# A change to a kernel

A Trainium2 kernel in Tile for eight cores. Each change is traced through the code before it is run; then its result is given, and at the end why.

## The inputs

From the reference program:

~~~python
kernel_name = 'mk_adj_resnorm_d4_adj_r2_6e0825'
~~~

The reference program's inputs, by name, type and shape, before any split over the cores:

~~~text
x: bfloat16 [8, 1024, 64]
adj: bfloat16 [1024, 1024]
L0_gnn_H: bfloat16 [1024, 64]
L0_gnn_W: bfloat16 [64, 64]
L0_gnn_W_ind: bfloat16 [64, 64]
L0_gnn_a_node: bfloat16 [64]
L0_gnn_a_gn: bfloat16 [64]
L0_gnn_a_ge: bfloat16 [64]
L0_gnn_fcW: bfloat16 [64, 128]
L0_gnn_fcb: bfloat16 [128]
L0_gnn_av: bfloat16 [128]
L1_gnn_Wh: bfloat16 [8, 64, 128]
L1_gnn_bh: bfloat16 [8, 128]
L1_gnn_W_out: bfloat16 [1024, 64]
L1_gnn_b_out: bfloat16 [64]
L2_gnn_intervention_value: bfloat16 [1, 64]
L2_gnn_W1: bfloat16 [64, 128]
L2_gnn_b1: bfloat16 [64]
L2_gnn_W2: bfloat16 [64, 64]
L2_gnn_b2: bfloat16 [64]
L3_gnn_W: bfloat16 [64, 64]
L3_gnn_a: bfloat16 [128]
~~~

## The kernel

This version passes the check below. Parts that the changes do not touch are left out, as marked.

~~~python
import numpy as np
import ml_dtypes
import concourse.bass as bass
import concourse.tile as tile
from concourse import mybir
F32 = mybir.dt.float32
BF = mybir.dt.bfloat16
ACT = mybir.ActivationFunctionType
ALU = mybir.AluOpType
AX = mybir.AxisListType
_N_CORES = 8
_GROUPS = [list(range(8))]
_SLOTS = 12
_NEG = -1.0e30
def input_shard_spec():
    return {"x": (("core_a", "core_b", "hbm"), None, None)}
def _windows():
    w = (1.0 + np.arange(1024)) ** -0.5
    w = w / w.mean()
    p = np.clip(0.00390625 * w[:, None] * w[None, :], 0.0, 1.0)
    np.fill_diagonal(p, 1.0)
    pg = np.stack([1.0 - np.prod(1.0 - p[g * 64:(g + 1) * 64], axis=0) for g in range(16)])
    mean = np.cumsum(pg.reshape(16, 8, 128).sum(2), 1)
    sd = np.sqrt(np.cumsum((pg * (1 - pg)).reshape(16, 8, 128).sum(2), 1))
    nbg = np.ceil((mean[:, -1] + 4.0 * sd[:, -1]) / 128).astype(int)
    lo = np.concatenate([np.zeros((16, 1)), np.floor(mean[:, :-1] - 5.0 * sd[:, :-1])], 1).clip(0).astype(int)
    hi = np.minimum(np.ceil(mean + 5.0 * sd).astype(int), nbg[:, None] * 128)
    nb = np.maximum(nbg[0::2], nbg[1::2])
    top = hi[:, -1].copy()
    for t in range(1, 8):
        top[2 * t:2 * t + 2] = top[2 * t:2 * t + 2].max()
    hi[:, -1] = top
    wid = np.maximum((hi - lo)[0::2], (hi - lo)[1::2])
    lo = np.minimum(lo, top[:, None] - np.repeat(wid, 2, axis=0))
    off = np.concatenate([[0], np.cumsum(nb)]) * 128
    return ([int(v) for v in nb], [int(v) for v in nbg], lo.tolist(), wid.tolist(),
            [int(v) for v in top], [int(v) for v in off[:-1]], int(off[-1]))
_NB, _NBG, _LO, _WID, _TOP, _OFF, _SLT = _windows()
_WMAX = max(128, max(max(w) for w in _WID[:4]))
_OKN = 651
_ALL = 127.5
def _constants():
    idx = np.arange(128)
    tri = np.tile(np.triu(np.ones((64, 64), np.float32)), (2, 1))
    tris = np.triu(np.ones((128, 128), np.float32), 1)
    triu = np.triu(np.ones((128, 128), np.float32))
    cneg = np.zeros((128, 128), np.float32)
    for par in range(2):
        cneg[par * 64:par * 64 + 63, par * 64 + 63] = -1.0
    iota = np.tile(np.arange(256, dtype=np.float32), (128, 1))
    half = (idx[:, None] // 64 == np.arange(2)[None]).astype(np.float32)
    e63 = (idx[:, None] % 64 == 63).astype(np.float32)
    parts = dict(e63=e63, tri=tri, tris=tris, triu=triu, cneg=cneg, iota=iota, half=half,
                 pidx=idx[:, None].astype(np.float32))
    offs, cols, n = {}, [], 0
    for k, v in parts.items():
        offs[k] = (n, n + v.shape[1])
        cols.append(v)
        n += v.shape[1]
    return np.ascontiguousarray(np.concatenate(cols, 1)), offs
def kernel(tc, ins, outs):
    _emit(tc, ins, outs, None)
def _emit(tc, ins, outs, dbg):
    nc = tc.nc
    V, S, G, T = nc.vector, nc.scalar, nc.gpsimd, nc.tensor
    def mm(out, lhsT, rhs, start=True, stop=True):
        return T.matmul(out, lhsT, rhs, start=start, stop=stop, skip_group_check=True)
    from contextlib import ExitStack
    with ExitStack() as ctx:
        cp = ctx.enter_context(tc.sbuf_pool(name="consts", bufs=1))
        wp = ctx.enter_context(tc.sbuf_pool(name="work", bufs=1))
        rp = ctx.enter_context(tc.sbuf_pool(name="rot", bufs=2))
        pp = ctx.enter_context(tc.psum_pool(name="psum", bufs=1))
        def pa(name):
            return pp.tile([128, 1024], F32, name=name, tag="A", bufs=2)
        def pb(shape, name, dt=F32):
            return pp.tile(shape, dt, name=name, tag="B", bufs=3)
        def pc_(shape, name, dt=F32):
            return pp.tile(shape, dt, name=name, tag="C", bufs=1)
        home = {}
        def sb(shape, name, dt=BF, tag=None, pool=wp):
            tag = tag or name
            return home.setdefault(tag, pool).tile(shape, dt, name=name, tag=tag)
        def cb(shape, name, dt=BF, tag=None):
            return sb(shape, name, dt, tag, cp)
        S.preload_act_table_set("exp_and_others")
        cnp, coff = _constants()
        cst_d = nc.inline_tensor(cnp.astype(ml_dtypes.bfloat16), name="kconst")
        cst = cb([128, cnp.shape[1]], "cst")
        def cc(k, p0=0, p1=128):
            a, b = coff[k]
            return cst[p0:p1, a:b]
        def load(shape, name, src, eng=None, dt=BF):
            t_ = cb(shape, name, dt)
            (eng or nc.sync).dma_start(out=t_[:], in_=src)
            return t_
        col = lambda k: ins[k][:].rearrange("(p o) -> p o", o=1)
        row = lambda k: ins[k][:].rearrange("(o f) -> o f", o=1).to_broadcast([128, 64])
        eye = cb([128, 128], "eye")
        eye_d = nc.inline_tensor(np.eye(128).astype(ml_dtypes.bfloat16), name="keye")
        nc.sync.dma_start(out=eye[:], in_=eye_d[:, :])
        I128 = eye[:]
        I64 = eye[0:64, 0:64]
        xn = load([128, 8, 64], "xn", ins["x"][0, :, :].rearrange("(t p) f -> p t f", p=128))
        Hn = load([128, 8, 64], "Hn", ins["L0_gnn_H"][:, :].rearrange("(t p) f -> p t f", p=128))
        nc.sync.dma_start(out=cst[:], in_=cst_d[:, :])
        Wx = cb([64, 66], "Wx")
        nc.sync.dma_start(out=Wx[:, 0:64], in_=ins["L0_gnn_W"][:, :])
        avec = cb([64, 2], "avec")
        nc.sync.dma_start(out=avec[:, 0:1], in_=col("L0_gnn_a_node"))
        nc.sync.dma_start(out=avec[:, 1:2], in_=col("L0_gnn_a_gn"))
        age = load([128, 64], "age", row("L0_gnn_a_ge"))
        fcW = cb([128, 128], "fcW")
        nc.sync.dma_start(out=fcW[0:64, :], in_=ins["L0_gnn_fcW"][:, :])
        fca = cb([128, 2], "fca")
        nc.sync.dma_start(out=fca[:, 0:1], in_=col("L0_gnn_fcb"))
        nc.sync.dma_start(out=fca[:, 1:2], in_=col("L0_gnn_av"))
        Wind = load([64, 64], "Wind", ins["L0_gnn_W_ind"][:, :])
        adjN = cb([128, 8, 1024], "adjN")
        for t in range(2):
            nc.sync.dma_start(out=adjN[:, t * 4:t * 4 + 4, :],
                              in_=ins["adj"][t * 512:t * 512 + 512, :].rearrange("(t p) m -> p t m", p=128))
        lod = nc.inline_tensor(np.tile(np.concatenate([np.array(_LO, np.float32).T.reshape(-1),
                                                       np.repeat(np.array(_WID, np.float32), 2, axis=0).T.reshape(-1)])[None],
                                       (128, 1)), name="klo")
        lot = load([128, 256], "lot", lod[:, :], nc.gpsimd, F32)
        Wh = load([64, 8, 128], "Wh", ins["L1_gnn_Wh"][:, :, :].rearrange("h f d -> f h d"))
        bh = load([8, 128], "bh", ins["L1_gnn_bh"][:, :])
        Wo = load([128, 8, 64], "Wo", ins["L1_gnn_W_out"][:, :].rearrange("(h d) f -> d h f", d=128))
        nc.gpsimd.dma_start(out=fcW[64:128, :], in_=ins["L0_gnn_fcW"][:, :])
        adjT = cb([128, 8, 1024], "adjT")
        QQ = cb([128, 8, 2, 8, 64], "QQ")
        for mt in range(8):
            nc.sync.dma_start_transpose(out=adjT[:, mt, :], in_=ins["adj"][:, mt * 128:(mt + 1) * 128])
        rep_d = nc.inline_tensor(np.tile(np.eye(64), (1, 8)).astype(ml_dtypes.bfloat16), name="krep")
        for hf in range(2):
            r = slice(64 - hf * 64, 128 - hf * 64)
            nc.sync.dma_start(out=QQ[r, :, hf, :, :].rearrange("p t h j -> p t (h j)"),
                              in_=rep_d[:, :][:, None, :].to_broadcast([64, 8, 512]))
        bo = load([128, 64], "bo", row("L1_gnn_b_out"), nc.gpsimd)
        iv = load([64, 1], "iv", ins["L2_gnn_intervention_value"][0, :].rearrange("(p o) -> p o", o=1), nc.gpsimd)
        W1 = load([64, 128], "W1", ins["L2_gnn_W1"][:, :], nc.gpsimd)
        W2 = cb([64, 2, 64], "W2")
        nc.gpsimd.dma_start(out=W2[:, 0, :], in_=ins["L2_gnn_W2"][:, :])
        b1 = cb([128, 1], "b1")
        nc.gpsimd.dma_start(out=b1[0:64, :], in_=col("L2_gnn_b1"))
        nc.gpsimd.dma_start(out=b1[64:128, :], in_=col("L2_gnn_b1"))
        b2 = load([64, 1], "b2", col("L2_gnn_b2"), nc.gpsimd)
        b2B = load([128, 64], "b2B", row("L2_gnn_b2"), nc.gpsimd)
        W3 = load([64, 64], "W3", ins["L3_gnn_W"][:, :], nc.gpsimd)
        a3 = load([64, 2], "a3", ins["L3_gnn_a"][:].rearrange("(o p) -> p o", p=64), nc.gpsimd)
        ones = cb([128, 128], "ones")
        G.memset(ones[:], 1.0)
        okt = cb([128, _OKN], "okt")
        okn = [0]
        def okay(src, op, val, eng=None):
            sh = list(src.shape)
            n = int(np.prod(sh[1:]))
            o = okt[0:sh[0], okn[0]:okn[0] + n]
            if len(sh) == 3:
                o = o.rearrange("p (a b) -> p a b", a=sh[1])
            elif len(sh) == 4:
                o = o.rearrange("p (a b c) -> p a b c", a=sh[1], b=sh[2])
            (eng or G).tensor_scalar(o, src, val, None, op)
            okn[0] += n
        navc = cb([128, 1], "navc")
        V.tensor_scalar(navc[:], fca[:, 1:2], -1.0, None, ALU.mult)
        fcbf = cb([128, 1], "fcbf", F32)
        V.tensor_copy(fcbf[:], fca[:, 0:1])
        pidx4 = cb([128, 1], "pidx4", F32)
        V.tensor_scalar(pidx4[:], cc("pidx"), 4.0, None, ALU.add)
        eps = cb([128, 1], "eps", F32)
        V.memset(eps[:], 1e-5)
        def layernorm(pre, outs_, parts=2):
            n = 8 // parts
            for i in range(parts):
                c = slice(i * n, i * n + n)
                st = rp.tile([128, n, 6], F32, name="ln_st", tag="ln_st")
                ag = rp.tile([128, n, 2], F32, name="ln_ag", tag="ln_ag")
                for t in range(n):
                    V.bn_stats(st[:, t, :], pre[:, i * n + t, :])
                for t in range(n):
                    V.bn_aggr(ag[:, t, :], st[:, t, :])
                lnv = rp.tile([128, n], F32, name="ln_ln", tag="ln_ln")
                S.activation(lnv[:], ag[:, :, 1], ACT.Ln, bias=eps[:])
                rstd = rp.tile([128, n], F32, name="ln_rstd", tag="ln_rstd")
                S.activation(rstd[:], lnv[:], ACT.Exp, scale=-0.5)
                cent = rp.tile([128, n, 64], F32, name="ln_cent", tag="ln_cent")
                V.tensor_tensor(cent[:], pre[:, c, :], ag[:, :, 0:1].to_broadcast([128, n, 64]), ALU.subtract)
                for eng, o in outs_:
                    eng.tensor_tensor(o[:, c, :], cent[:], rstd[:, :, None].to_broadcast([128, n, 64]), ALU.mult)
        ps = pb([64, 1024], "ps_xT", BF)
        for t in range(8):
            T.transpose(ps[:, t * 128:(t + 1) * 128], xn[:, t, :], I128)
        xT = cb([64, 1024], "xT")
        S.activation(xT[:], ps[:], ACT.Copy)
        maskN = cb([128, 8, 2, 64], "maskN")
        V.tensor_scalar(maskN[:, :, 0, :], Hn[:], 0.0, None, ALU.is_gt)
        V.tensor_copy(maskN[:, :, 1, :], maskN[:, :, 0, :])
        ps = pb([128, 512], "ps_mT", BF)
        for t in range(8):
            T.transpose(ps[(t // 4) * 64:(t // 4) * 64 + 64, (t % 4) * 128:(t % 4) * 128 + 128], maskN[:, t, 0, :], I128)
        maskP = cb([128, 512], "maskP")
        V.tensor_copy(maskP[:], ps[:])
        ps = pb([64, 64], "ps_wt", BF)
        T.transpose(ps[:], Wx[:, 0:64], I64)
        WT = cb([64, 64], "WT")
        V.tensor_copy(WT[:], ps[:])
        ps = pb([64, 2], "ps_wa")
        mm(ps[:], WT[:], avec[:])
        V.tensor_copy(Wx[:, 64:66], ps[:])
        bg = tc.high_priority(-4000)
        bg.__enter__()
        pct = pc_([128, 8, 16], "ps_cnt")
        for t in range(8):
            for mt in range(8):
                mm(pct[:, mt, t * 2:t * 2 + 2], adjN[:, t, mt * 128:(mt + 1) * 128], cc("half"))
        mem = sb([128, 8, 16], "mem")
        V.tensor_scalar(mem[:], pct[:], 1.0, None, ALU.min)
        prk_ = pc_([128, 8, 16], "ps_rank")
        for mt in range(8):
            mm(prk_[:, mt, :], cc("triu"), mem[:, mt, :], start=mt == 0, stop=False)
        for mt in range(7):
            mm(prk_[:, mt + 1:8, :], ones[:], mem[:, mt:mt + 1, :].to_broadcast([128, 7 - mt, 16]), start=False)
        key = sb([128, 8, 16], "rkey", F32)
        V.tensor_tensor(key[:], prk_[:], mem[:], ALU.mult)
        V.tensor_tensor(key[:], key[:], lot[:, 0:128].rearrange("p (a g) -> p a g", g=16), ALU.subtract)
        kl = sb([128, 8, 8, 2], "kl")
        V.tensor_copy(kl[:].rearrange("p t m g -> p m t g"), key[:].rearrange("p m (t g) -> p m t g", g=2))
        iotaW = cb([128, _WMAX, 16], "iotaW")
        G.tensor_copy(iotaW[:], cc("iota")[:, 1:_WMAX + 1][:, :, None].to_broadcast([128, _WMAX, 16]))
        LN = cb([128, 2, _SLT], "LN")
        negc = cb([128, 1], "negc", F32)
        V.memset(negc[:], _NEG)
        for t in range(8):
            for hf in range(2):
                lo_, hi_ = _OFF[t] + _TOP[2 * t + hf], _OFF[t] + _NBG[2 * t + hf] * 128
                if hi_ > lo_:
                    V.memset(LN[:, hf, lo_:hi_], 0.0)
        iota1 = cc("iota")
        Sel = [None] * 8
        def selectors(t):
            W = max(_WID[t])
            if t < 4:
                sel = cb([128, W, 16], f"sel{t}")
                for w0, w1 in ((0, W // 4), (W // 4, W // 2), (W // 2, 3 * W // 4), (3 * W // 4, W)):
                    V.tensor_tensor(sel[:, w0:w1, :], iotaW[:, w0:w1, :],
                                    kl[:, t:t + 1, :, :].rearrange("p o m g -> p o (m g)").to_broadcast([128, w1 - w0, 16]),
                                    ALU.is_equal)
                Sel[t] = [[sel[:, 0:_WID[t][mt], 2 * mt + hf] for hf in range(2)] for mt in range(8)]
                return
            sel = cb([128, sum(_WID[t]), 2], f"sel{t}")
            sl = []
            o = 0
            for mt in range(8):
                W = _WID[t][mt]
                for hf in range(2):
                    G.tensor_scalar(sel[:, o:o + W, hf], iota1[:, 1:W + 1], key[:, mt, 2 * t + hf:2 * t + hf + 1],
                                    None, ALU.is_equal)
                sl.append([sel[:, o:o + W, hf] for hf in range(2)])
                o += W
            Sel[t] = sl
        for t in (0, 1, 4, 5, 6, 7):
            selectors(t)
        bg.__exit__(None, None, None)
        ph = pa("ps_h")
        phv = ph[:].rearrange("p (a c) -> p a c", a=2)[:, :, 0:264].rearrange("p a (t f) -> p a t f", t=4)
        psy = pb([128, 8, 64], "ps_y")
        for t in range(8):
            mm(phv[:, t // 4, t % 4, :], xT[:, t * 128:(t + 1) * 128], Wx[:])
        for t in range(8):
            mm(psy[:, t, :], xT[:, t * 128:(t + 1) * 128], Wind[:])
        sl0 = sb([128, 2, 4], "sl0", F32)
        V.tensor_scalar(sl0[:], phv[:, :, :, 64], 0.2, None, ALU.mult)
        V.tensor_tensor(sl0[:], sl0[:], phv[:, :, :, 64], ALU.max)
        we = sb([128, 8], "we", F32)
        S.activation(we[:].rearrange("p (a t) -> p a t", a=2), sl0[:], ACT.Exp)
        hN = cb([128, 8, 65], "hN")
        S.activation(hN[:].rearrange("p (a t) f -> p a t f", a=2)[:, :, :, 0:64], phv[:, :, :, 0:64], ACT.Copy)
        hw = sb([128, 8, 65], "hw")
        V.tensor_tensor(hw[:, :, 0:64].rearrange("p (a t) f -> p a t f", a=2), phv[:, :, :, 0:64],
                        we[:].rearrange("p (a t) -> p a t", a=2)[:, :, :, None].to_broadcast([128, 2, 4, 64]), ALU.mult)
        V.tensor_copy(hw[:, :, 64], we[:])
        V.tensor_copy(hN[:, :, 64].rearrange("p (a t) -> p a t", a=2), phv[:, :, :, 65])
        psa = pb([128, 65], "ps_agg")
        for t in range(8):
            mm(psa[:], maskN[:, t, :, :].rearrange("p a f -> p (a f)"), hw[:, t, :], start=t == 0, stop=t == 7)
        tri = cc("tri")
        pcum = pb([128, 512], "ps_cum")
        for hf in range(2):
            r = slice(hf * 64, hf * 64 + 64)
            mm(pcum[r, :], tri[r, :], maskP[r, :])
        rden = sb([128, 1], "rden", F32)
        V.reciprocal(rden[:], psa[:, 64:65])
        aggn = cb([128, 2, 64], "aggn")
        V.tensor_scalar(aggn[:, 1, :], psa[:, 0:64], rden[:], None, ALU.mult)
        V.tensor_scalar(aggn[:, 0, :], aggn[:, 1, :], -1.0, None, ALU.mult)
        ex = sb([128, 64], "ex", F32)
        S.activation(ex[:], aggn[:, 1, :], ACT.Exp)
        yN = cb([128, 8, 65], "yN")
        S.activation(yN[:, :, 0:64], psy[:], ACT.Copy)
        G.memset(yN[:, :, 64:65], 1.0)
        keyP = cb([128, 512], "keyP")
        V.tensor_tensor(keyP[:], pcum[:], maskP[:], ALU.mult)
        V.tensor_scalar(ex[:], ex[:], 1.0, -1.0, ALU.min, ALU.add)
        heN = sb([128, 64], "heN")
        V.tensor_tensor(heN[:], ex[:], aggn[:, 1, :], ALU.max)
        ps = pb([64, 128], "ps_heT", BF)
        T.transpose(ps[:], heN[:], I128)
        gej = sb([128, 64], "gej", F32)
        V.tensor_tensor(gej[:], aggn[:, 1, :], age[:], ALU.mult)
        heT = sb([64, 128], "heT")
        S.activation(heT[:], ps[:], ACT.Copy)
        gef = sb([128, 1], "gef", F32)
        V.reduce_sum(gef[:], gej[:], axis=AX.X)
        gw = sb([128, 2], "gw")
        V.tensor_copy(gw[:, 0:1], gef[:])
        pst = pb([128, 128], "ps_t1")
        mm(pst[:], fcW[0:64, :], heT[:])
        t1 = sb([128, 128], "t1")
        S.activation(t1[:], pst[:], ACT.Tanh, bias=fcbf[:])
        OHs = cb([128, 4, 512], "OHs")
        for k in range(3):
            V.tensor_scalar(OHs[:, k, :], keyP[:], float(k + 1), None, ALU.is_equal)
        pse = pb([128, 1], "ps_se")
        mm(pse[:], t1[:], fca[:, 1:2])
        wb = gw[:, 1:2]
        S.activation(wb, pse[:], ACT.Exp)
        pcn = pa("ps_cumN")
        pcnv = pcn[:].rearrange("p (a c) -> p a c", a=2)[:, :, 0:256].rearrange("p a (t e) -> p a t e", t=4)
        for t in range(8):
            r = slice((t // 4) * 64, (t // 4) * 64 + 64)
            mm(pcnv[:, t // 4, t % 4, :], maskP[r, (t % 4) * 128:(t % 4) * 128 + 128], tri[r, :])
        keyN = cb([128, 8, 66], "keyN")
        V.tensor_tensor(keyN[:, :, 0:64].rearrange("p (a t) e -> p a t e", a=2), pcnv,
                        maskN[:, :, 0, :].rearrange("p (a t) e -> p a t e", a=2), ALU.mult)
        rem = sb([128, 8], "rem")
        V.tensor_scalar(rem[:].rearrange("p (a t) -> p a t", a=2), pcnv[:, :, :, 63], 3.0, 0.0, ALU.subtract, ALU.max)
        pbs = pb([128, 8], "ps_base")
        mm(pbs[:], cc("tris"), rem[:])
        base = sb([128, 8], "base")
        V.tensor_copy(base[:], pbs[:])
        G.tensor_copy(keyN[:, :, 64], base[:])
        G.tensor_copy(keyN[:, :, 65], cc("pidx").to_broadcast([128, 8]))
        top = sb([128, 8], "top")
        V.tensor_tensor(top[:], base[:], rem[:], ALU.add)
        iota8 = iotaW[:, 0:128, 0:8]
        G1 = sb([128, 128, 8], "G1")
        V.tensor_tensor(G1[:], iota8, base[:, None, :].to_broadcast([128, 128, 8]), ALU.is_gt)
        G2 = sb([128, 128, 8], "G2")
        V.tensor_tensor(G2[:], iota8, top[:, None, :].to_broadcast([128, 128, 8]), ALU.is_le)
        OHn = cb([128, 128, 8], "OHn")
        V.tensor_tensor(OHn[:], G1[:], G2[:], ALU.mult)
        pk = pa("ps_key")
        pkv = pk[:].rearrange("p (a c) -> p a c", a=2)[:, :, 0:264].rearrange("p a (t e) -> p a t e", t=4)
        for t in range(8):
            mm(pkv[:, t // 4, t % 4, :], OHn[:, :, t], keyN[:, t, :])
        prk = sb([128, 2, 4], "prk", F32)
        V.tensor_scalar(prk[:], pkv[:, :, :, 64], -1.0, pidx4[:], ALU.mult, ALU.add)
        OHe = sb([128, 4, 2, 64], "OHe")
        dve_gate = V.tensor_tensor(OHe[:].rearrange("p t a e -> p a t e"), pkv[:, :, :, 0:64],
                        prk[:, :, :, None].to_broadcast([128, 2, 4, 64]), ALU.is_equal)
        nid = sb([128, 8], "nid")
        V.tensor_scalar(nid[:].rearrange("p (a t) -> p a t", a=2), pkv[:, :, :, 65], 1.0, None, ALU.add)
        ps = pb([128, 512], "ps_oe", BF)
        for t in range(4):
            pe_gate = T.transpose(ps[:, t * 128:(t + 1) * 128], OHe[:, t, :, :].rearrange("p a e -> p (a e)"), I128)
        S.activation(OHs[:, 3, :], ps[:], ACT.Copy)
        OHp = cb([128, 128, 8], "OHp")
        bg = tc.high_priority(-300)
        bg.__enter__()
        g1, g2 = tc.issue_after(dve_gate.ins), tc.issue_after(pe_gate.ins)
        g1.__enter__()
        g2.__enter__()
        ps = pc_([128, 8, 64], "ps_whT", BF)
        for h in range(8):
            T.transpose(ps[:, h, :], Wh[:, h, :], I64)
        WhT = cb([128, 8, 64], "WhT")
        S.activation(WhT[:], ps[:], ACT.Copy)
        psb = pc_([128, 8], "ps_bh", BF)
        T.transpose(psb[:], bh[:], eye[0:8, 0:8])
        W0 = sb([128, 8, 2, 64], "W0", BF, "G1")
        V.tensor_tensor(W0[:], WhT[:, :, None, :].to_broadcast([128, 8, 2, 64]),
                        WhT[:, :, 63:64, None].to_broadcast([128, 8, 2, 64]), ALU.subtract)
        Wb = sb([128, 8, 2, 64], "Wb", BF, "G2")
        V.tensor_copy(Wb[:], W0[:])
        V.tensor_copy(Wb[:, :, :, 63], psb[:, :, None].to_broadcast([128, 8, 2]))
# ... lines 388 to 400 left out
        B2 = cb([128, 8, 64], "B2")
        S.activation(B2[:], ps[:], ACT.Copy, scale=0.01)
        def gather(out, t, lhs, bk, swap=False):
            started = set()
            for mt in range(8):
                W = _WID[t][mt]
                for hf in range(2):
                    lo = _LO[2 * t + hf][mt]
                    x0, x1_ = max(lo, bk * 512), min(lo + W, bk * 512 + 512)
                    if x0 < x1_:
                        o = (64 - hf * 64) if swap else hf * 64
                        mm(out[o:o + 64, x0 - bk * 512:x1_ - bk * 512], lhs(mt, hf),
                           Sel[t][mt][hf][:, x0 - lo:x1_ - lo], start=hf not in started, stop=False)
                        started.add(hf)
        def neg(t):
            for bk in range((_NB[t] + 3) // 4):
                pn = pc_([128, 512], "ps_N")
                gather(pn, t, lambda mt, hf: adjT[:, mt, t * 128 + hf * 64:t * 128 + hf * 64 + 64], bk, True)
                for hf in range(2):
                    r = slice(64 - hf * 64, 128 - hf * 64)
                    n = min(_TOP[2 * t + hf] - bk * 512, 512)
                    o = _OFF[t] + bk * 512
                    if n > 0:
                        S.activation(LN[r, hf, o:o + n], pn[r, 0:n], ACT.Identity, scale=-_NEG, bias=negc[r, :])
        for t in (0, 1, 4, 5):
            neg(t)
# ... lines 427 to 443 left out
        beta = sb([128, 8, 4], "beta")
        S.activation(betaf[:].rearrange("p (a t) k -> p a t k", a=2), plv, ACT.Tanh, scale=0.5)
        V.tensor_scalar(beta[:], betaf[:], 0.5, 0.5, ALU.mult, ALU.add)
        U = cb([128, 8, 65, 4], "U")
# ... lines 448 to 451 left out
        for t2 in range(4):
# ... lines 453 to 463 left out
            DA = rp.tile([128, 2, 2, 64, 4], BF, name="DA", tag="P", bufs=3)
# ... lines 465 to 468 left out
            z = rp.tile([128, 2, 64, 4], BF, name="z", tag="z")
            V.tensor_tensor(z[:], DA[:, :, 0], beta[:, tq, None, :].to_broadcast([128, 2, 64, 4]), ALU.mult)
            V.tensor_tensor(z[:], z[:], DA[:, :, 1], ALU.add)
            E = rp.tile([128, 2, 64, 4], BF, name="E", tag="E")
            E_i.append(S.activation(E[:], z[:], ACT.Exp))
            V.tensor_scalar(E[:], E[:], 1.0, -1.0, ALU.min, ALU.add)
            V.tensor_tensor(E[:], E[:], z[:], ALU.max)
# ... lines 476 to 496 left out
        pair = sb([128, 8, 2, 64], "pair")
# ... lines 498 to 502 left out
        def pair_attention(pair, tables):
# ... lines 504 to 506 left out
            for a in range(2):
# ... lines 508 to 514 left out
                tt.append(sb([128, 2, 512], f"tt{a}", BF, f"R{a + 2}"))
                S.activation(tt[a][:].rearrange("p k c -> p (k c)"), pk[:], ACT.Tanh, bias=fcbf[:])
            pdd = pb([128, 8], "ps_dd")
            for t in range(8):
# ... lines 519 to 521 left out
            td = sb([128, 8], "td", F32)
            td_i = S.activation(td[:], pdd[:], ACT.Tanh, scale=0.5)
            if tables:
              with tc.issue_after(td_i.ins):
# ... lines 526 to 553 left out
        def turn(a):
            for t in range(a * 4, a * 4 + 4):
                for hf in range(2):
                    r = slice(hf * 64, hf * 64 + 64)
                    g = T.transpose(ps[r, t, :], xa[r, t, :], eye[r, hf * 64:hf * 64 + 64])
            V.tensor_copy(xaX[:, a * 4:a * 4 + 4, :], ps[:, a * 4:a * 4 + 4, :])
            return g
        def query(t):
            pq = pb([128, 8, 64], "ps_q")
            for h in range(8):
                for hf in range(2):
                    r = slice(hf * 64, hf * 64 + 64)
                    mm(pq[r, h, :], A2[r, h, :], xaX[r, t, :], start=h == 0, stop=False)
            prod = rp.tile([128, 8, 64], BF, name="prod", tag="prod")
            V.tensor_tensor(prod[:], pq[:], xaX[:, t:t + 1, :].to_broadcast([128, 8, 64]), ALU.mult)
            g = mm(pq[:].rearrange("p h j -> p (h j)"), cc("cneg"), prod[:].rearrange("p h j -> p (h j)"), start=False)
            S.activation(QQ[0:64, t, 0, :, :], pq[0:64, :, :], ACT.Copy)
            V.tensor_copy(QQ[64:128, t, 1, :, :], pq[64:128, :, :])
            return g
        Vs = cb([128, _SLT // 128, 2, 64], "Vs")
        def keys(t):
            keys_x(t)
            keys_v(t)
        def keys_x(t):
            for bk in range((_NB[t] + 3) // 4):
                px = pc_([128, 512], "ps_x")
                gather(px, t, lambda mt, hf: xa[:, mt, :], bk)
                for hf in range(2):
                    r = slice(hf * 64, hf * 64 + 64)
                    n = min(_TOP[2 * t + hf] - bk * 512, 512)
                    o = _OFF[t] + bk * 512
                    if n > 0:
                        V.tensor_copy(LN[r, hf, o:o + n], px[r, 0:n])
        def keys_v(t):
            lst = [(b, hf) for b in range(_NB[t]) for hf in range(2) if b < _NBG[2 * t + hf]]
            for c in range(0, len(lst), 8):
                part = lst[c:c + 8]
                pv = pb([128, 8, 64], "ps_V")
                for i, (b, hf) in enumerate(part):
                    mm(pv[:, i, :], LN[:, hf, _OFF[t] + b * 128:_OFF[t] + (b + 1) * 128], eye[:, hf * 64:hf * 64 + 64])
                o = (_OFF[t] // 128) * 2 + c
                g = V.tensor_copy(Vs[:].rearrange("p b a f -> p (b a) f")[:, o:o + len(part), :], pv[:, 0:len(part), :])
            return g
# ... lines 597 to 613 left out
        def scores(t, u):
            pS = pa("ps_S")
            for i, (hf, b) in enumerate(u):
                q = slice(_OFF[t] + b * 128, _OFF[t] + (b + 1) * 128)
                mm(pS[:, i * 512:(i + 1) * 512], LN[:, hf, q], QQ[:, t, hf, :, :].rearrange("p h j -> p (h j)"))
            P = rp.tile([128, 1024], BF, name="P", tag="P", bufs=3)
            n = len(u) * 512
            S.activation(P[:, 0:n], pS[:, 0:n], ACT.Exp)
            return P
        def values(t, u, last, P):
            first = t not in pU
            if first:
                pU[t] = pb([128, 4, 2, 64], "ps_U")
            for i, (hf, b) in enumerate(u):
                for hp in range(4):
                    mm(pU[t][:, hp, hf, :], P[:, i * 512 + hp * 128:i * 512 + hp * 128 + 128],
                       Vs[:, _OFF[t] // 128 + b, hf, :], start=first and i == 0 and hp == 0, stop=False)
        def hidden(t):
            pu = pU.pop(t)
            V.reciprocal(rhA[:, t], pu[:, :, :, 63])
            un = rp.tile([128, 4, 2, 64], BF, name="un", tag="z")
            V.tensor_tensor(un[:], pu[:], rhA[:, t, :, :, None].to_broadcast([128, 4, 2, 64]), ALU.mult)
            pt = pb([128, 512], "ps_uT", BF)
            for hp in range(4):
                T.transpose(pt[:, hp * 128:hp * 128 + 128], un[:, hp, :, :].rearrange("p a f -> p (a f)"), I128)
            ut = rp.tile([128, 8, 64], BF, name="ut", tag="E")
            V.tensor_copy(ut[:].rearrange("p h j -> p (h j)"), pt[:])
            return t, ut
        def hidden2(t, ut):
# ... lines 643 to 648 left out
            R = rp.tile([128, 8, 2, 64], BF, name="R", tag="R", bufs=2)
            S.activation(R[:, :, 0, :], pz[0], ACT.Relu, scale=0.99)
            V.tensor_scalar(R[:, :, 1, :], pz[1], 0.0, 0.99, ALU.max, ALU.mult)
            py = pb([128, 64], "ps_y1")
# ... lines 653 to 661 left out
        HK = cb([66, 1024], "HK", BF, "OHn")
        HQ = cb([66, 1024], "HQ", BF, "OHp")
        G.memset(V2[:, :, 64:65], 1.0)
        G.memset(HK[64:66, :], 1.0)
        def out_prologue(t0, t1):
# ... lines 667 to 672 left out
            hx = rp.tile([128, n, 66], BF, name="hx", tag="prod")
# ... lines 674 to 682 left out
        def out_scores(nh, m2):
            pS = pa("ps_S2")
            cols = slice(nh * 512, nh * 512 + 512)
            for i in range(2):
                mt = 2 * m2 + i
                mm(pS[:, i * 512:i * 512 + 512], HK[:, mt * 128:(mt + 1) * 128], HQ[:, cols], stop=False)
                mm(pS[:, i * 512:i * 512 + 512], I128, negT[:, mt, cols], start=False)
            P = rp.tile([128, 2, 512], BF, name="P", tag="P", bufs=3)
            S.activation(P[:].rearrange("p a b -> p (a b)"), pS[:], ACT.Exp)
            return nh, m2, P
        pO = {}
        def out_values(nh, m2, P):
            if nh not in pO:
                pO[nh] = pb([128, 4, 65], "ps_O")
            for i in range(2):
                mt = 2 * m2 + i
                for t in range(4):
                    mm(pO[nh][:, t, :], P[:, i, t * 128:(t + 1) * 128], V2[:, mt, :],
                       start=m2 == 0 and i == 0 and t == 0, stop=mt == 7)
        def keep_warm(n):
            pw = pc_([128, 512], "ps_warm")
            for _ in range(n):
                mm(pw[:], I128, adjT[:, 0, 0:512])
# ... lines 706 to 708 left out
        def out_finish(a):
            c = slice(a * 4, a * 4 + 4)
            V.reciprocal(ro[:, c], pO[a][:, :, 64])
            V.tensor_tensor(oo[:, c, :], pO[a][:, :, 0:64], ro[:, c, None].to_broadcast([128, 4, 64]), ALU.mult)
            V.scalar_tensor_tensor(oo[:, c, :], oo[:, c, :], 0.01, oo[:, c, :], ALU.mult, ALU.max)
            V.tensor_tensor(pre1[:, c, :], oo[:, c, :], x1[:, c, :], ALU.add)
# ... lines 715 to 718 left out
        def finish_hidden():
            hidden2(*hid)
            for at, a, b in ((4, 0, 4), (6, 4, 7), (7, 7, 8)):
                if hid[0] == at:
                    out_prologue(a, b)
        for i, (t, u, last) in enumerate(units):
            P = scores(t, u)
# ... lines 726 to 825 left out
        def binary(i0, i1):
            for i in range(i0, i1):
                dd = Db[i // 8][:, (i % 8) * 128:(i % 8 + 1) * 128]
                mm(pbin[:], dd, dd, start=i == 0, stop=i == 63)
# ... lines 830 to 837 left out
        def layer2(x2, xb2):
# ... lines 839 to 843 left out
            for step in range(3):
                ph = [pb([128, 256], "ps_h2") for _ in range(2)]
                u = rp.tile([128, 2, 2, 2, 64], BF, name="u", tag="z")
                def gathered(tiles, c, first=False, last=False):
                    for i, mt in enumerate(tiles):
                        for hf in range(2):
                            st = first if isinstance(first, bool) else first[hf]
                            mm(ph[c][hf * 64:hf * 64 + 64, :], u[:, (mt % 4) // 2, mt // 4, mt % 2, :],
                               adjT[:, mt, hf * 512 + c * 256:hf * 512 + c * 256 + 256],
                               start=st and i == 0, stop=last and i == len(tiles) - 1)
                def rectified(c):
                    hT[c] = rp.tile([128, 256], BF, name="hT", tag="E")
                    S.activation(hT[c][:], ph[c][:], ACT.Relu, bias=(b1f if step == 0 else b1e)[:])
                if step == 0:
                    pua = pa("ps_u")
# ... lines 859 to 935 left out
        E2 = sb([128, 8], "E2", F32)
        S.activation(E2[:].rearrange("p (a t) -> p a t", a=2), pwv[:, :, :, 64], ACT.Exp)
        for a in range(2):
            c = slice(a * 512, a * 512 + 512)
            S.activation(R3[:, c], pe1[:, c], ACT.Exp, scale=0.8)
        F2 = sb([128, 8], "F2", F32)
        S.activation(F2[:].rearrange("p (a t) -> p a t", a=2), pwv[:, :, :, 64], ACT.Exp, scale=0.2)
        nF2 = sb([128, 8], "nF2", F32)
        V.tensor_scalar(nF2[:], F2[:], -1.0, None, ALU.mult)
# ... lines 945 to 965 left out
        FW = sb([128, 8, 65], "FW", BF, "keyN")
# ... lines 967 to 977 left out
        for mt in (1, 3, 5, 7):
            Ps[mt] = sb([128, 1024], f"P3_{mt}", BF, {1: "pairT", 3: "R2", 5: "G1", 7: "G2"}[mt])
            S.activation(Ps[mt][:], R3[:], ACT.Relu, scale=E2[:, mt:mt + 1], bias=nF2[:, mt:mt + 1])
            if split[mt] is G:
                G.tensor_tensor(Ps[mt][:], Ps[mt][:], adjT[:, mt, :], ALU.mult)
# ... lines 983 to 988 left out
        for i, mt in enumerate(order):
            if mt not in split:
                Ps[mt] = rp.tile([128, 1024], BF, name="P3", tag="P", bufs=3)
# ... lines 992 to 1017 left out
        for a in range(2):
            c = slice(a * 4, a * 4 + 4)
            V.tensor_tensor(o3[:, c, :], pO[a][:, :, 0:64], r3[:, c, None].to_broadcast([128, 4, 64]), ALU.mult)
            S.activation(e3[:, c, :], o3[:, c, :], ACT.Exp)
            V.scalar_tensor_tensor(o3[:, c, :], o3[:, c, :], 0.0, x3r[:, c, :], ALU.max, ALU.add)
            V.scalar_tensor_tensor(pre3[:, c, :], e3[:, c, :], 1.0, o3[:, c, :], ALU.min, ALU.add)
        def slow():
            def gat_rows(KT, hN_, D, nt, An):
                pS = pa("ps_gs")
                for c in range(2):
                    mm(pS[:, c * 512:c * 512 + 512], KT[:, nt * 128:nt * 128 + 128], KT[:, c * 512:c * 512 + 512])
                sc = sb([128, 1024], "gs_s", F32, "sel0")
                V.tensor_tensor(sc[:], pS[:], An[:, nt, :], ALU.mult)
                zz = sb([128, 1024], "gs_z", BF, "sel2")
                V.tensor_scalar(zz[:], sc[:], 0.0, -1e16, ALU.is_equal, ALU.mult)
                V.tensor_tensor(sc[:], sc[:], zz[:], ALU.add)
                return attend(sc, [hN_[:, mt, 0:D] for mt in range(8)], D)
            def attend(sc, vals, D):
# ... lines 1036 to 1039 left out
                Pf = rp.tile([128, 1024], BF, name="Pf", tag="P", bufs=3)
                S.activation(Pf[:], sc[:], ACT.Exp, bias=mx[:], accum_out=den[:])
                pt = pb([128, 1024], "ps_gT", BF)
                for mt in range(8):
                    T.transpose(pt[:, mt * 128:mt * 128 + 128], Pf[:, mt * 128:mt * 128 + 128], I128)
                PT = rp.tile([128, 1024], BF, name="PT", tag="P", bufs=3)
# ... lines 1046 to 1052 left out
            def turned(tiles, name, tag, n=64):
                pt = pb([n, 1024], "ps_tu", BF)
                for t in range(8):
                    T.transpose(pt[:, t * 128:t * 128 + 128], tiles[t], I128)
                o = cb([n, 1024], name, BF, tag)
                V.tensor_copy(o[:], pt[:])
                return o
            def elu(dst, src, tmp):
                V.tensor_scalar(tmp, src, 0.0, None, ALU.min)
                S.activation(tmp, tmp, ACT.Exp)
                V.tensor_scalar(dst, src, 0.0, None, ALU.max)
                V.scalar_tensor_tensor(dst, tmp, -1.0, dst, ALU.add, ALU.add)
            def masked(dst, sc, mk, neg_, tmp):
                V.tensor_scalar(tmp, mk, 1.0, neg_, ALU.subtract, ALU.mult)
                V.tensor_tensor(dst, sc, mk, ALU.mult)
                V.tensor_tensor(dst, dst, tmp, ALU.add)
            def rows_of(view):
                An = cb([128, 8, 1024], "An", BF, "adjN")
                for t in range(8):
                    pt = pb([128, 1024], "ps_An", BF)
                    for mt in range(8):
                        T.transpose(pt[:, mt * 128:mt * 128 + 128], view(t, mt), I128)
                    V.tensor_copy(An[:, t, :], pt[:])
                return An
# ... lines 1077 to 1094 left out
            den = sb([128, 1], "gs_d", F32)
            S.activation(tm[:], sl[:], ACT.Exp, bias=mx[0:64], accum_out=den[0:64])
            rd = sb([128, 1], "gs_r", F32)
            V.reciprocal(rd[0:64], den[0:64])
# ... lines 1099 to 1103 left out
            alT = rp.tile([128, 8, 64], BF, name="s_alT", tag="z")
# ... lines 1105 to 1116 left out
            for t in range(8):
                mm(pg_[:], alT[:, t, :], hs[:, t, 0:64], start=t == 0, stop=t == 7)
            ag = sb([64, 64], "s_ag")
            V.tensor_copy(ag[:], pg_[:])
            agf = sb([64, 64], "s_agf", F32, "gej")
            V.tensor_copy(agf[:], pg_[:])
# ... lines 1123 to 1126 left out
            V.tensor_copy(heb[:, 0, :], hef[:])
            V.tensor_copy(heb[:, 1, :], ag[:])
            pt = pb([64, 3, 128], "ps_sT", BF)
            T.transpose(pt[:, 0, 0:64], heb[:, 0, :], I64)
# ... lines 1131 to 1137 left out
            ts = sb([128, 64], "s_ts", BF, "heT")
            S.activation(ts[:], pp_[:, 0, :], ACT.Tanh, bias=fcbf[:])
            avB = sb([128, 128], "s_avB", BF, "t1")
            V.tensor_copy(avB[:], fca[:, 1:2].to_broadcast([128, 128]))
# ... lines 1142 to 1146 left out
            for e0 in range(0, 64, 16):
                pS = pa("ps_sB")
                for e in range(16):
                    ec = sb([64, 128], "s_ec", BF, "heb")
                    V.tensor_copy(ec[:], eye[0:64, e0 + e:e0 + e + 1].to_broadcast([64, 128]))
                    mm(pS[:, e * 64:e * 64 + 64], ec[:], ag[:])
                V.tensor_copy(agB[:, e0:e0 + 16, :].rearrange("p e f -> p (e f)"), pS[:])
            gs = sb([128, 8, 64], "s_g", F32, "fa")
            for t in range(8):
# ... lines 1156 to 1161 left out
                den = sb([128, 1], "gs_d", F32)
                S.activation(lc[:], lc[:], ACT.Exp, bias=mx[:], accum_out=den[:])
                rd = sb([128, 1], "gs_r", F32)
                V.reciprocal(rd[:], den[:])
                V.tensor_scalar(lc[:], lc[:], rd[:], None, ALU.mult)
                S.activation(lt[:], sg[:, 1, :], ACT.Tanh, scale=0.5, bias=hg[:, t:t + 1])
                V.tensor_scalar(lt[:], lt[:], 0.5, 0.5, ALU.mult, ALU.add)
                for c in range(4):
# ... lines 1170 to 1189 left out
            prs = rp.tile([128, 8, 2, 64], BF, name="s_pair", tag="E")
# ... lines 1191 to 1260 left out
            w3s = rp.tile([128, 8, 64], BF, name="s_w3", tag="z")
# ... lines 1262 to 1314 left out
~~~

## The check

Each version is built for the chip and then run in the instruction-level simulator with its race detector on. The run must end, and the outputs must be finite and agree with the reference within bounds. A version can fail by a data race, a semaphore race, a deadlock, NaN or inf, wrong values, a read of memory that it has not written, or a refusal by the build. The simulator fills memory that was never written with NaN and refuses most reads of bytes that still belong to an earlier tile. Tile gives a tile its slot at its first write; tiles of one tag take their slots in the order in which the code first writes them, while other ready work may be reordered; a deadlock over slots is found when the kernel is built.

## Change 1, to the kernel above

~~~diff
--- before.py
+++ after.py
@@ -181,10 +181,8 @@
                     V.bn_stats(st[:, t, :], pre[:, i * n + t, :])
                 for t in range(n):
                     V.bn_aggr(ag[:, t, :], st[:, t, :])
-                lnv = rp.tile([128, n], F32, name="ln_ln", tag="ln_ln")
-                S.activation(lnv[:], ag[:, :, 1], ACT.Ln, bias=eps[:])
                 rstd = rp.tile([128, n], F32, name="ln_rstd", tag="ln_rstd")
-                S.activation(rstd[:], lnv[:], ACT.Exp, scale=-0.5)
+                G.tensor_scalar(rstd[:], ag[:, :, 1], 1e-5, -0.5, ALU.add, ALU.pow)
                 cent = rp.tile([128, n, 64], F32, name="ln_cent", tag="ln_cent")
                 V.tensor_tensor(cent[:], pre[:, c, :], ag[:, :, 0:1].to_broadcast([128, n, 64]), ALU.subtract)
                 for eng, o in outs_:
~~~

### Trace

1. The diff has one hunk, inside `layernorm`. It deletes the `ln_ln` tile and the ScalarE `ACT.Ln` with `bias=eps[:]`. It keeps the `rstd` tile (tag `ln_rstd`, pool `rot`, bufs=2). It replaces the ScalarE `ACT.Exp` with `scale=-0.5` by `G.tensor_scalar(rstd[:], ag[:, :, 1], 1e-5, -0.5, ALU.add, ALU.pow)`. No PSUM tile, semaphore call or index elsewhere changes.

2. Arithmetic. The old pair gives exp(-0.5 * ln(var + 1e-5)). The new line follows the order shown by `V.tensor_scalar(ex[:], ex[:], 1.0, -1.0, ALU.min, ALU.add)`: the first scalar goes with the first op, the second with the second. That gives (var + 1e-5) ** -0.5, the same function. Swapped scalars would have given var - 0.5 raised to 1e-5, but 1e-5 sits with `add` and -0.5 with `pow`. The values agree up to rounding, and the ScalarE table error drops out.

3. Could the power be NaN or inf? Its base is a variance plus 1e-5. `bn_aggr` writes mean and variance into `ag[:, t, :]`: index 0 is subtracted as the mean in `cent`, index 1 was the input of `Ln`. The old logarithm also needed a positive base. With variance 0 the result is about 316, which is finite.

4. Coverage for parts=2: n = 4, i = 0 and 1. `ag` is [128, 4, 2], and `ag[:, :, 1]` is [128, 4] with a step of 2 floats. Output `rstd[:]` is [128, 4]. The loop `for t in range(n)` writes t = 0, 1, 2, 3, so all four variances exist before the read. For another value of `parts`, n changes on both operands alike. Shapes match and nothing unwritten is read.

5. Is the operand memory legal for GpSimd? `ag` and `rstd` come from `rp`, an SBUF pool; the Trainium skill's PSUM page bars GpSimd from PSUM, and neither operand lies there. Both are F32, with 4-byte-aligned starts. A step of 8 bytes is a valid dim.

6. Is `pow` accepted for `tensor_scalar` on GpSimd? Printed GpSimd uses of `tensor_scalar` have `is_equal` with `None`, and `okay` passes an op with a value. None prints `pow`. The Trainium skill does not say which ALU ops GpSimd accepts. Two immediate scalars form an ordinary two-op instruction, and no printed line excludes the op. This stays an open risk of a build refusal rather than a found fault.

7. Ordering. VectorE writes `ag`, GpSimd reads it, then `eng.tensor_tensor(o[:, c, :], cent[:], rstd[:, :, None]...)` reads `rstd` on VectorE or GpSimd. All are tile accesses outside any printed critical section, so Tile records the RAW edges and emits the waits. If `eng` is G, a GpSimd instruction reads what the preceding GpSimd instruction wrote. Partition p is written and read by the same Q7 core, as both operands start at partition 0, and Tile tracks that dependency as well.

8. Slots. `ln_rstd` has two buffers. Calls i = 0 and i = 1 take the two slots, and the next call waits for the readers of the slot that it takes. Those readers follow the write directly, and read only `cent` and `rstd`. `ag` also has two slots; its release now waits on GpSimd and on the VectorE `cent` subtraction. Does this form a cycle? GpSimd waits for `bn_aggr`, and the next `bn_aggr` into that slot waits for an earlier GpSimd read. The chain only runs forward. Removing `ln_ln` removes slot waits.

9. Could added GpSimd work close a cycle with `issue_after`? `tc.issue_after(dve_gate.ins)` and `tc.issue_after(pe_gate.ins)` order only VectorE and TensorE instructions, and `td_i` orders ScalarE ones. Moving work off ScalarE removes it from any such ScalarE edge. The GpSimd instruction gains none from these gates.

10. Leftovers. `V.memset(eps[:], 1e-5)` still writes `eps`, perhaps with no reader left; a tile with a writer and no reader needs only its release. No printed line reads `lnv` afterwards. Any activation in the unprinted lines has its table load placed by the compiler, so dropping `Ln` cannot leave `Exp` without its table. Space falls slightly.

11. Weighing: formula, shapes, memory and waits close. The riskiest new access is the GpSimd read of `ag[:, :, 1]`, closed by the `bn_aggr` loop over every t and by Tile's recorded dependency. The one remaining doubt is acceptance of `pow` on GpSimd. The forecast is a pass.

Verdict before the run: it passes the check (chance of passing: 80 in 100).

### Result

The version was refused by the build.

~~~text
AssertionError: tensor_scalar on nc.gpsimd: op0=add and op1=pow must each be one of bypass, add, subtract, mult, max, min, is_equal, is_gt, is_ge, is_le, is_lt, the Pool engine's TENSOR_SCALAR op set (neuron-cc: NCC_IXCG966 "Instruction engine check failed (Pool)"; a bit-vector op pair is a Vector-engine-only form there, NCC_IBIR766). not_equal and the bit-vector ops run on nc.vector.tensor_scalar; divide, pow, mod and abs_max on neither engine's tensor_scalar
~~~

## Trying a fix

The message refuses `op1=pow` in a `tensor_scalar` on `nc.gpsimd`; its `op0=add` is in the listed set. The line is the one the change adds in `layernorm`, with 1e-5 for `add` and -0.5 for `pow`. Step 6 of the trace named this acceptance as open but did not find it at fault. Moving the line to VectorE would not help, since the message bars `pow` from both engines' `tensor_scalar`. No other printed line uses `pow`. This repair supplies 1/sqrt(var + 1e-5) without it and without the removed `Ln` and `Exp`. GpSimd can form h = (var + 1e-5) * 0.5 and the start s = h + 0.5. VectorE then repeats s = 0.5 * s + h / s and takes the reciprocal. This keeps the work off ScalarE.

~~~diff
--- before.py
+++ after.py
@@ -183,5 +183,12 @@
                     V.bn_aggr(ag[:, t, :], st[:, t, :])
                 rstd = rp.tile([128, n], F32, name="ln_rstd", tag="ln_rstd")
-                G.tensor_scalar(rstd[:], ag[:, :, 1], 1e-5, -0.5, ALU.add, ALU.pow)
+                G.tensor_scalar(ag[:, :, 1], ag[:, :, 1], 1e-5, 0.5, ALU.add, ALU.mult)
+                G.tensor_scalar(rstd[:], ag[:, :, 1], 0.5, None, ALU.add)
+                quo = rp.tile([128, n], F32, name="ln_ln", tag="ln_ln")
+                for _ in range(14):
+                    V.reciprocal(quo[:], rstd[:])
+                    V.tensor_tensor(quo[:], quo[:], ag[:, :, 1], ALU.mult)
+                    V.scalar_tensor_tensor(rstd[:], rstd[:], 0.5, quo[:], ALU.mult, ALU.add)
+                V.reciprocal(rstd[:], rstd[:])
                 cent = rp.tile([128, n, 64], F32, name="ln_cent", tag="ln_cent")
                 V.tensor_tensor(cent[:], pre[:, c, :], ag[:, :, 0:1].to_broadcast([128, n, 64]), ALU.subtract)
~~~

Only `add` and `mult` remain on GpSimd, and the VectorE forms all occur elsewhere in the kernel. Fourteen rounds converge to fp32 rounding for var + 1e-5 from 1e-5 to about 1e6, always with a positive divisor. The mean in `ag` stays untouched. `quo` takes back the removed `ln_ln` space, so the total matches the passing kernel. The remaining risk is a changed order among left-out lines, or a build limit reached through the added VectorE instructions. Chance of passing: 80 in 100.

The patched version passed the check.

The run confirms that the build takes this form and that the values stay within bounds; it was not run on a chip. The patch cures the fault, but gives up the single GpSimd power: VectorE gains 43 instructions per part. "the VectorE forms all occur elsewhere in the kernel" is not borne out by the printed code: no printed line elsewhere pairs `mult` with `add` in `scalar_tensor_tensor` or takes a reciprocal in place. The quoted range was not tested by itself.

## Why change 1 failed

The rule that decides the case comes from the build's message: each op of a GpSimd `tensor_scalar` is tested against a fixed set, whatever the operands hold. Before the change no `tensor_scalar` raised anything to a power here. `ACT.Ln` and `ACT.Exp` on ScalarE made the inverse root, so the test had nothing to refuse. Shapes, slots and ordering play no part in the refusal.

On a chip. The build refuses this version, so no program exists and nothing reaches a chip.

The trace in hindsight. Step 6 found the right place but left it as an open risk. It said: "Two immediate scalars form an ordinary two-op instruction, and no printed line excludes the op." That let the missing prohibition count in favour of acceptance, although the step itself noted that no printed line uses `pow`; a two-op form being ordinary says nothing about which ops the engine takes. The printed code offered a hint: the original computed the inverse root with `ACT.Ln` and `ACT.Exp`. The deciding op set appears only in the message. Someone who knows that set could decide the case from the added line alone.

Step 11 then let this doubt weigh less than the points that had closed, and forecast a pass. What step 10 says of table loads has no bearing on the refusal. The arithmetic of step 2 and the shapes of step 4 hold, and neither could save an instruction that the build does not accept. The patched version reads the same variances from `ag[:, :, 1]` on GpSimd and passes, so the access that step 11 called the riskiest was not the fault.

To carry over. When a change gives a `tensor_scalar` a new ALU op or moves it to another engine, check each of its two ops against the set that the instruction accepts on that engine; `pow` is accepted by neither engine's `tensor_scalar`, so an inverse root there has to be built from accepted instructions.
